# A change to a kernel

A Trainium2 kernel in raw Bass. Each change is traced through the code before it is run; then its result is given, and at the end why.

## The inputs

The reference program's inputs, by name, type and shape:

~~~text
x: float32 [6250, 256]
src: int32 [206250]
dst: int32 [206250]
L0_gnn_W: float32 [256, 256]
L0_gnn_att_src: float32 [4, 64]
L0_gnn_att_dst: float32 [4, 64]
L0_gnn_bias: float32 [256]
L0_ffn_ln_w: float32 [256]
L0_ffn_ln_b: float32 [256]
L0_ffn_W: float32 [256, 256]
L0_ffn_b: float32 [256]
~~~

## The kernel

This version passes the check below. Parts that the changes do not touch are left out, as marked.

~~~python
import concourse.bass as bass
from concourse import mybir
from contextlib import ExitStack
F32 = mybir.dt.float32
I32 = mybir.dt.int32
U32 = mybir.dt.uint32
ALU = mybir.AluOpType
ACT = mybir.ActivationFunctionType
AX = mybir.AxisListType
N, C, H, HID = 6250, 256, 4, 64
E_IN = 206250
P = 128
NT = -(-N // P)
NX = NT + NT % 2
TAIL = N - (NT - 1) * P
NODES = NX * P
ZROW = NT * P
ROW = C + H
T = 8
BE = P * T
NB = -(-E_IN // BE)
EPAD = NB * BE
STEPS = NB - 1 + NT
R = 5
assert STEPS % R == 0
LAG = 3
EL = 125
assert E_IN % EL == 0
EC = E_IN // EL
NEG = -1.0e30
SLOPE = 0.2
EPS = 1e-5
ITERS = 30
CH = 2
NC = NX // CH
U = 5
assert NC % U == 0
HS = 100.0
class Chain:
    def __init__(self, eng, sem, done=0):
        self.eng, self.sem, self.base, self.n, self.reg = eng, sem, done, 0, 0
    def add(self, ins):
        self.n += 1
        return ins.then_inc(self.sem, 1)
    def wait(self):
        self.eng.wait_ge(self.sem, self.reg + (self.base + self.n))
def turns(eng, count, body, chain=None):
    start = chain.n if chain else 0
    body(0)
    if chain:
        per = chain.n - start
        chain.base, chain.n = chain.base + chain.n, 0
    with eng.Fori(1, count) as i:
        if chain:
            chain.reg = (i - 1) * per
        body(i)
    if chain:
        assert chain.n == per
        chain.base, chain.n, chain.reg = chain.base + per * (count - 1), 0, 0
def wait_count(eng, sem, count):
    if isinstance(count, int) and count <= 0:
        return
    eng.wait_ge(sem, count)
def build(nc, x, src, dst, gW, att_src, att_dst, gbias, ln_w, ln_b, fW, fb, out):
    srcp = nc.dram_tensor("srcp", (EPAD,), U32).ap()
    dstp = nc.dram_tensor("dstp", (EPAD + 8,), F32).ap()
    haug = nc.dram_tensor("haug", (NODES, ROW), F32).ap()
    anode = nc.dram_tensor("anode", (NODES, H), F32).ap()
    agg = nc.dram_tensor("agg", (NT * P, ROW), F32).ap()
    with ExitStack() as ctx:
        sb = lambda name, shape, dt=F32: ctx.enter_context(nc.sbuf_tensor(name, shape, dt))
        sem = lambda name: ctx.enter_context(nc.semaphore(name))
        res = dict(
            X=sb("X", [P, NX, C]),
            ident=sb("ident", [P, P]),
            iota_k=sb("iota_k", [P, STEPS]),
            is_last_lane=sb("is_last_lane", [P, T]),
            head_reset=sb("head_reset", [P, T]),
# ... lines 79 to 84 left out
            base_k=sb("base_k", [P, STEPS]),
            first_k=sb("first_k", [P, STEPS]),
            keep_k=sb("keep_k", [P, STEPS]),
            tab_i=sb("tab_i", [1, 3, STEPS], I32),
            WT=sb("WT", [P, 2, C]),
# ... lines 90 to 96 left out
def prepare(nc, sem, res, x, src, dst, gW, att_src, att_dst, gbias, ln_w, ln_b, fW, fb,
            srcp, dstp, haug, anode):
    X, ident, iota_k, mv, rstd, nmr, ve = (res[n] for n in ("X", "ident", "iota_k", "mv", "rstd", "nmr", "ve"))
    bst, half_neg, is_last_lane, head_reset = (res[n] for n in ("bst", "half_neg", "is_last_lane", "head_reset"))
    base_k, first_k, keep_k, tab_i = (res[n] for n in ("base_k", "first_k", "keep_k", "tab_i"))
    WT, b100, gbb = res["WT"], res["b100"], res["gbb"]
    MB = NB - 1 - P
    with ExitStack() as ctx:
        sb = lambda name, shape, dt=F32: ctx.enter_context(nc.sbuf_tensor(name, shape, dt))
        pb = lambda name: ctx.enter_context(nc.psum_tensor(name, [P, 512], F32))
# ... lines 107 to 122 left out
        W = sb("W", [P, 2, C + 2 * H])
# ... lines 124 to 162 left out
        TURN = 2
# ... lines 164 to 211 left out
            def _(pool):
                ch = Chain(pool, s_pprep)
                nc.gpsimd.memset(X[:, NT - 1:NX, :], 0.0)
                nc.gpsimd.memset(padsrc[:, :], 0)
                ch.add(nc.gpsimd.memset(padrow[:, :], 8191.0))
                ch.wait()
                nc.gpsimd.memset(padrow[:, 0:1], -1.0).then_inc(s_pads, 1)
                nc.gpsimd.iota(iota_i[:, :], pattern=[[1, STEPS]], base=0, channel_multiplier=0)
                nc.gpsimd.iota(part_i[:, :], pattern=[[0, 1]], base=0, channel_multiplier=1)
                nc.gpsimd.iota(lane_i[:, :], pattern=[[1, T]], base=0, channel_multiplier=T).then_inc(s_iota, 1)
                nc.gpsimd.memset(ones[:, :], 1.0).then_inc(s_ones, 1)
                ch.add(nc.gpsimd.memset(half_neg[:, :], -0.5))
                ch.wait()
                pool.wait_ge(s_stats, 1)
                ch.add(nc.gpsimd.tensor_tensor(rstd[:, :], ve[:, :], half_neg[:, :], ALU.pow))
                ch.wait()
                ch.add(nc.gpsimd.tensor_tensor(nmr[:, :], rstd[:, :], mv[:, :, 0], ALU.mult))
                ch.wait()
                nc.gpsimd.tensor_scalar(nmr[:, :], nmr[:, :], -1.0, None, ALU.mult).then_inc(s_rstd, 1)
# ... lines 231 to 350 left out
def attend(nc, sem, res, srcp, dstp, haug, anode, agg):
    ident, iota_k, is_last_lane, head_reset = (res[n] for n in ("ident", "iota_k", "is_last_lane", "head_reset"))
    base_k, first_k, keep_k, tab_i = (res[n] for n in ("base_k", "first_k", "keep_k", "tab_i"))
    with ExitStack() as ctx:
        sb = lambda name, shape, dt=F32: ctx.enter_context(nc.sbuf_tensor(name, shape, dt))
        pb = lambda name: ctx.enter_context(nc.psum_tensor(name, [P, 512], F32))
        idx = sb("idx", [P, R, T], U32)
        dw = sb("dw", [P, R, T + 2])
        selfr = sb("selfr", [P, R, ROW])
        an = sb("an", [P, R, H])
        G = sb("G", [P, R, T, ROW])
        acc = sb("acc", [P, R, ROW])
        neq = sb("neq", [P, T + 1])
        ff = sb("ff", [P, T])
        tr = sb("tr", [P, 2 * H])
        rel = sb("rel", [P, T])
        fadd = sb("fadd", [P, H, T])
        onehot = sb("onehot", [P, T, P])
        onehotT = sb("onehotT", [P, T, P])
        sv = sb("sv", [P, H, T])
        seg = sb("seg", [P, H, T])
        ffT = sb("ffT", [H, P])
        run = sb("run", [H, P + 1])
        ent = sb("ent", [P, H, T])
        full = sb("full", [P, H, T])
        lastmax = sb("lastmax", [P, T, H + 1])
        absent = sb("absent", [P, 1])
        mx = sb("mx", [P, 2, H])
        zz = sb("zz", [P, 2, H])
        nodev = sb("nodev", [P, 3, H])
        dal = sb("dal", [P, H])
        alpha = sb("alpha", [P, H])
        scaled = sb("scaled", [P, ROW])
        ez = sb("ez", [P, T, H])
        el = sb("el", [P, T, H])
        ps_ot = [pb(f"ps_ot{i}") for i in range(2)]
        ps_tr = pb("ps_tr")
        ps_in = pb("ps_in")
        ps_mn = pb("ps_mn")
        ps_ex = pb("ps_ex")
        ps_sum = [pb(f"ps_sum{i}") for i in range(2)]
        TH = T // 2
        LOADS = 5
        s_ld = [sem(f"s_ld{u}") for u in range(R)]
        s_g = [sem(f"s_g{u}") for u in range(R)]
        s_st = [sem(f"s_st{u}") for u in range(R)]
        s_onehot = sem("s_onehot")
        s_ot = sem("s_ot")
        s_otc = sem("s_otc")
        s_tr = sem("s_tr")
        s_trT = sem("s_trT")
        s_ffT = sem("s_ffT")
        s_run = sem("s_run")
        s_enter = sem("s_enter")
        s_lastmax = sem("s_lastmax")
        s_mn = sem("s_mn")
        s_nodev = sem("s_nodev")
        s_ex = sem("s_ex")
        s_dal = sem("s_dal")
        s_alpha = sem("s_alpha")
        s_el = sem("s_el")
        s_w = sem("s_w")
        s_msg = sem("s_msg")
        s_sum = sem("s_sum")
        s_acc = sem("s_acc")
        s_datt = sem("s_datt")
        s_patt = sem("s_patt")
        TURNS = STEPS // R
        with nc.Block() as block:
            @block.sync
            def _(sp):
                def load(i, u):
                    k = i * R + u
                    wait_count(sp, s_acc, k + 1 - R)
                    sp.nop(nofuse=True)
                    eb = sp.value_load(tab_i[0:1, 0, bass.ds(k, 1)], min_val=0, max_val=EPAD - BE)
# ... lines 427 to 434 left out
                def store(i, u):
                    k = i * R + u
                    sp.wait_ge(s_acc, k + 1)
                    sp.nop(nofuse=True)
                    if u:
                        sp.wait_ge(s_st[u - 1], (i + 1) * 16)
                    else:
                        wait_count(sp, s_st[R - 1], i * 16)
                    sp.nop(nofuse=True)
                    nb = sp.value_load(tab_i[0:1, 1, bass.ds(k, 1)], min_val=0, max_val=(NT - 1) * P)
                    sp.dma_start(agg[bass.ds(nb, P), :], acc[:, u, :]).then_inc(s_st[u], 16)
                def traffic(i):
                    for u in range(R):
                        load(i, u)
                        if u >= LAG:
                            store(i, u - LAG)
                        elif not isinstance(i, int):
                            store(i - 1, u - LAG + R)
                turns(sp, TURNS, traffic)
                for u in range(R - LAG, R):
                    store(TURNS - 1, u)
                for u in range(R):
                    sp.wait_ge(s_st[u], TURNS * 16)
            @block.gpsimd
            def _(pool):
                def gather(i):
                    for u in range(R):
                        pool.wait_ge(s_ld[u], (i + 1) * (16 * LOADS))
                        pool.nop(nofuse=True)
                        for t in range(T):
                            pool.indirect_dma_start(
                                out=G[:, u, t, :], out_offset=None, in_=haug[:, :],
                                in_offset=bass.IndirectOffsetOnAxis(ap=idx[:, u, t:t + 1], axis=0),
                            ).then_inc(s_g[u], 16)
                turns(pool, TURNS, gather)
            @block.scalar
            def _(act):
                def weights(i):
                    for u in range(R):
                        k = i * R + u
                        act.wait_ge(s_ot, k + 1)
                        for b in range(2):
                            last = nc.scalar.activation(onehotT[:, b * TH:(b + 1) * TH, :],
                                                        ps_ot[b][:, :].rearrange("p (t e) -> p t e", e=P), ACT.Copy)
                        last.then_inc(s_otc, 1)
                        act.wait_ge(s_trT, k + 1)
                        nc.scalar.activation(ffT[:, :], ps_tr[0:H, P:2 * P], ACT.Copy).then_inc(s_ffT, 1)
                        act.wait_ge(s_dal, k + 1)
                        nc.scalar.activation(alpha[:, :], dal[:, :], ACT.Exp).then_inc(s_alpha, 1)
                        act.wait_ge(s_el, k + 1)
                        nc.scalar.activation(G[:, u, :, C:ROW], el[:, :, :], ACT.Exp).then_inc(s_w, 1)
                turns(act, TURNS, weights)
            @block.vector
            def _(dve):
# ... lines 489 to 491 left out
                v.memset(mx[:, :, :], 0.0)
                ch.add(v.memset(acc[:, R - 1, :], 0.0))
                ch.wait()
                def step(i):
                    for u in range(R):
                        k = i * R + u
                        col = bass.ds(k, 1)
                        prev = (u - 1) % R
                        dve.wait_ge(s_ld[u], (i + 1) * (16 * LOADS))
                        v.tensor_tensor(neq[:, :], dw[:, u, 1:T + 2], dw[:, u, 0:T + 1], ALU.not_equal)
                        v.tensor_scalar(ff[:, :], dw[:, u, 1:T + 1], dw[:, u, 0:1], NEG, ALU.not_equal, ALU.mult)
                        v.tensor_scalar(tr[:, H:2 * H], dw[:, u, T:T + 1].to_broadcast([P, H]), dw[:, u, 0:1], NEG,
                                        ALU.not_equal, ALU.mult)
                        v.tensor_scalar(rel[:, :], dw[:, u, 1:T + 1], base_k[:, col], None, ALU.subtract)
                        v.tensor_copy(nodev[:, 2, :], an[:, u, :])
                        v.scalar_tensor_tensor(out=mx[:, 0, :], in0=mx[:, 1, :], scalar=keep_k[:, col],
                                               in1=selfr[:, u, C:ROW], op0=ALU.mult, op1=ALU.add)
                        v.scalar_tensor_tensor(out=scaled[:, 0:C], in0=acc[:, prev, 0:C], scalar=keep_k[:, col],
                                               in1=selfr[:, u, 0:C], op0=ALU.mult, op1=ALU.add)
                        ch.add(v.tensor_scalar(scaled[:, C:ROW], acc[:, prev, C:ROW], keep_k[:, col],
                                               first_k[:, col], ALU.mult, ALU.add))
                        ch.wait()
                        v.scalar_tensor_tensor(out=fadd[:, :, :], in0=neq[:, 0:T].unsqueeze(1).to_broadcast([P, H, T]),
                                               scalar=NEG, in1=head_reset[:, :].unsqueeze(1).to_broadcast([P, H, T]),
                                               op0=ALU.mult, op1=ALU.add)
                        v.tensor_tensor(lastmax[:, :, H], neq[:, 1:T + 1], is_last_lane[:, :], ALU.max)
                        v.tensor_tensor(onehot[:, :, :], rel[:, :].unsqueeze(2).to_broadcast([P, T, P]),
                                        iota_k[:, 0:P].unsqueeze(1).to_broadcast([P, T, P]),
                                        ALU.is_equal).then_inc(s_onehot, 1)
                        dve.wait_ge(s_g[u], (i + 1) * (16 * T))
                        ch.add(v.tensor_copy(sv[:, :, :], G[:, u, :, C:ROW].rearrange("p t h -> p h t")))
                        ch.wait()
                        ch.add(v.tensor_tensor_scan(seg[:, :, :].rearrange("p h t -> p (h t)"),
                                                    fadd[:, :, :].rearrange("p h t -> p (h t)"),
                                                    sv[:, :, :].rearrange("p h t -> p (h t)"), NEG, ALU.add, ALU.max))
                        ch.wait()
                        v.tensor_copy(tr[:, 0:H], seg[:, :, T - 1]).then_inc(s_tr, 1)
                        dve.wait_ge(s_ffT, k + 1)
                        v.tensor_tensor_scan(run[:, 1:P + 1], ffT[:, :], ps_tr[0:H, 0:P], NEG,
                                             ALU.add, ALU.max).then_inc(s_run, 1)
                        dve.wait_ge(s_enter, k + 1)
                        ch.add(v.tensor_tensor(ent[:, :, :], ff[:, :].unsqueeze(1).to_broadcast([P, H, T]),
                                               ps_in[:, 0:H].unsqueeze(2).to_broadcast([P, H, T]), ALU.add))
                        ch.wait()
                        ch.add(v.tensor_tensor(full[:, :, :], seg[:, :, :], ent[:, :, :], ALU.max))
                        ch.wait()
                        v.tensor_tensor(lastmax[:, :, 0:H], full[:, :, :].rearrange("p h t -> p t h"),
                                        lastmax[:, :, H].unsqueeze(2).to_broadcast([P, T, H]),
                                        ALU.mult).then_inc(s_lastmax, 1)
                        dve.wait_ge(s_mn, k + 1)
                        ch.add(v.tensor_scalar(absent[:, :], ps_mn[:, H:H + 1], -1.0, -NEG, ALU.add, ALU.mult))
                        ch.wait()
                        ch.add(v.scalar_tensor_tensor(out=mx[:, 1, :], in0=ps_mn[:, 0:H], scalar=absent[:, :],
                                                      in1=mx[:, 0, :], op0=ALU.add, op1=ALU.max))
                        ch.wait()
                        ch.add(v.tensor_tensor(zz[:, :, :], mx[:, :, :],
                                               nodev[:, 2, :].unsqueeze(1).to_broadcast([P, 2, H]), ALU.add))
                        ch.wait()
                        v.scalar_tensor_tensor(out=nodev[:, 0:2, :], in0=zz[:, :, :], scalar=SLOPE, in1=zz[:, :, :],
                                               op0=ALU.mult, op1=ALU.max).then_inc(s_nodev, 1)
                        dve.wait_ge(s_nodev, k + 1)
                        v.tensor_tensor(dal[:, :], nodev[:, 0, :], nodev[:, 1, :], ALU.subtract).then_inc(s_dal, 1)
                        dve.wait_ge(s_alpha, k + 1)
                        v.tensor_tensor(scaled[:, 0:C].rearrange("p (h f) -> p h f", h=H),
                                        scaled[:, 0:C].rearrange("p (h f) -> p h f", h=H),
                                        alpha[:, :].unsqueeze(2).to_broadcast([P, H, HID]), ALU.mult)
                        ch.add(v.tensor_tensor(scaled[:, C:ROW], scaled[:, C:ROW], alpha[:, :], ALU.mult))
                        dve.wait_ge(s_ex, k + 1)
                        exv = ps_ex[:, 0:T * 2 * H].rearrange("p (t j h) -> p t j h", t=T, j=2)
                        ch.add(v.tensor_tensor(ez[:, :, :], G[:, u, :, C:ROW], exv[:, :, 1, :], ALU.add))
                        ch.wait()
                        ch.add(v.scalar_tensor_tensor(out=el[:, :, :], in0=ez[:, :, :], scalar=SLOPE, in1=ez[:, :, :],
                                                      op0=ALU.mult, op1=ALU.max))
                        ch.wait()
                        ch.add(v.tensor_tensor(ez[:, :, :], el[:, :, :], exv[:, :, 0, :], ALU.subtract))
                        ch.wait()
                        v.tensor_scalar(el[:, :, :], ez[:, :, :], 0.0, None, ALU.min).then_inc(s_el, 1)
                        dve.wait_ge(s_w, k + 1)
                        for b in range(2):
                            gh = G[:, u, b * TH:(b + 1) * TH, 0:C].rearrange("p t (h f) -> p t h f", h=H)
                            v.tensor_tensor(gh, gh, G[:, u, b * TH:(b + 1) * TH, C:ROW].unsqueeze(3)
                                            .to_broadcast([P, TH, H, HID]), ALU.mult).then_inc(s_msg, 1)
                        dve.wait_ge(s_sum, k + 1)
                        wait_count(dve, s_st[u], i * 16)
                        v.tensor_tensor(acc[:, u, :], scaled[:, :], ps_sum[u % 2][:, 0:ROW], ALU.add).then_inc(s_acc, 1)
                        dve.wait_ge(s_acc, k + 1)
                turns(dve, TURNS, step, ch)
            @block.tensor
            def _(pe):
                mm, xp = nc.tensor.matmul, nc.tensor.transpose
                def products(i):
                    for u in range(R):
                        k = i * R + u
                        pe.wait_ge(s_onehot, k + 1)
                        for t in range(T):
                            last = xp(ps_ot[t // TH][:, (t % TH) * P:(t % TH + 1) * P], onehot[:, t, :], ident[:, :])
                        last.then_inc(s_ot, 1)
                        pe.wait_ge(s_tr, k + 1)
                        xp(ps_tr[0:H, 0:P], tr[:, 0:H], ident[:, :])
                        xp(ps_tr[0:H, P:2 * P], tr[:, H:2 * H], ident[:, :]).then_inc(s_trT, 1)
                        pe.wait_ge(s_run, k + 1)
                        mm(ps_in[:, 0:H], run[:, 0:P], ident[0:H, 0:H], start=True, stop=True).then_inc(s_enter, 1)
                        pe.wait_ge(s_lastmax, k + 1)
                        for t in range(T):
                            last = mm(ps_mn[:, 0:H + 1], onehot[:, t, :], lastmax[:, t, :], start=(t == 0), stop=(t == T - 1))
                        last.then_inc(s_mn, 1)
                        pe.wait_ge(s_otc, k + 1)
                        pe.wait_ge(s_nodev, k + 1)
                        for t in range(T):
                            last = mm(ps_ex[:, t * 2 * H:(t + 1) * 2 * H], onehotT[:, t, :],
                                      nodev[:, 1:3, :].rearrange("p j h -> p (j h)"), start=True, stop=True)
                        last.then_inc(s_ex, 1)
                        for t in range(T):
                            if t % TH == 0:
                                pe.wait_ge(s_msg, 2 * k + (t // TH + 1))
                            last = mm(ps_sum[u % 2][:, 0:ROW], onehot[:, t, :], G[:, u, t, :], start=(t == 0), stop=(t == T - 1))
                        last.then_inc(s_sum, 1)
                turns(pe, TURNS, products)
def scan_ffn(nc, sem, res, agg, out):
    X, ident, mv, rstd, nmr, ve, bst, half_neg = (res[n] for n in ("X", "ident", "mv", "rstd", "nmr", "ve", "bst", "half_neg"))
    WT, b100, gbb = res["WT"], res["b100"], res["gbb"]
    QT = 7
    assert NT % QT == 0
    with ExitStack() as ctx:
        sb = lambda name, shape, dt=F32: ctx.enter_context(nc.sbuf_tensor(name, shape, dt))
        pb = lambda name: ctx.enter_context(nc.psum_tensor(name, [P, 512], F32))
# ... lines 618 to 630 left out
        XB = [0, 1, 2, 0, 1]
        XD = [2, 2, 5, 3, 3]
# ... lines 633 to 650 left out
        TURNS = NC // U
        ALL = ITERS * NC
# ... lines 653 to 662 left out
        with nc.Block() as block:
            @block.sync
            def _(sp):
                for b in range(NT // QT):
                    rows = agg[b * QT * P:(b + 1) * QT * P, :]
                    sp.dma_start(Hs[:, b * QT:(b + 1) * QT, :], rows[:, 0:C].rearrange("(t p) c -> p t c", p=P)).then_inc(s_agg, 16)
                sp.dma_start(den[:, :, :], agg[:, C:ROW].rearrange("(t p) h -> p t h", p=P)).then_inc(s_den, 16)
                sp.wait_ge(s_fin, 1)
                sp.dma_start(out[0:(NT - 1) * P, :].rearrange("(t p) c -> p t c", p=P), X[:, 0:NT - 1, :]).then_inc(s_out, 16)
                sp.dma_start(out[(NT - 1) * P:N, :], X[0:TAIL, NT - 1, :]).then_inc(s_out, 16)
                sp.wait_ge(s_out, 32)
# ... lines 674 to 723 left out
            def _(dve):
# ... lines 725 to 784 left out
                LEAD = 3
# ... lines 786 to 832 left out
def kernel(x, src, dst, L0_gnn_W, L0_gnn_att_src, L0_gnn_att_dst, L0_gnn_bias,
# ... lines 834 to 845 left out
    args = [nc.dram_tensor(n, a.shape, mybir.dt.from_np(a.dtype), kind="ExternalInput").ap() for n, a in arrays.items()]
    out = nc.dram_tensor("out", (N, C), F32, kind="ExternalOutput").ap()
# ... lines 848 to 850 left out
~~~

## The check

Each version is built for the chip and then run in the instruction-level simulator with its race detector on. The run must end, and the outputs must be finite and agree with the reference within bounds. A version can fail by a data race, a semaphore race, a deadlock, NaN or inf, wrong values, a read of memory that it has not written, or a refusal by the build. The simulator fills memory that was never written with NaN and refuses most reads of bytes that still belong to an earlier tile.

## Change 1, to the kernel above

~~~diff
--- before.py
+++ after.py
@@ -23,7 +23,7 @@
 STEPS = NB - 1 + NT
 R = 5
 assert STEPS % R == 0
-LAG = 3
+LAG = R
 EL = 125
 assert E_IN % EL == 0
 EC = E_IN // EL
@@ -44,19 +44,20 @@
         return ins.then_inc(self.sem, 1)
     def wait(self):
         self.eng.wait_ge(self.sem, self.reg + (self.base + self.n))
-def turns(eng, count, body, chain=None):
-    start = chain.n if chain else 0
-    body(0)
+def turns(eng, count, body, chain=None, written=1):
+    for i in range(written):
+        start = chain.n if chain else 0
+        body(i)
     if chain:
         per = chain.n - start
         chain.base, chain.n = chain.base + chain.n, 0
-    with eng.Fori(1, count) as i:
+    with eng.Fori(written, count) as i:
         if chain:
-            chain.reg = (i - 1) * per
+            chain.reg = (i - written) * per
         body(i)
     if chain:
         assert chain.n == per
-        chain.base, chain.n, chain.reg = chain.base + per * (count - 1), 0, 0
+        chain.base, chain.n, chain.reg = chain.base + per * (count - written), 0, 0
 def wait_count(eng, sem, count):
     if isinstance(count, int) and count <= 0:
         return
@@ -351,50 +352,58 @@
 def attend(nc, sem, res, srcp, dstp, haug, anode, agg):
     ident, iota_k, is_last_lane, head_reset = (res[n] for n in ("ident", "iota_k", "is_last_lane", "head_reset"))
     base_k, first_k, keep_k, tab_i = (res[n] for n in ("base_k", "first_k", "keep_k", "tab_i"))
+    BF16 = mybir.dt.bfloat16
     with ExitStack() as ctx:
         sb = lambda name, shape, dt=F32: ctx.enter_context(nc.sbuf_tensor(name, shape, dt))
-        pb = lambda name: ctx.enter_context(nc.psum_tensor(name, [P, 512], F32))
+        pb = lambda name, w=512, dt=F32: ctx.enter_context(nc.psum_tensor(name, [P, w], dt))
         idx = sb("idx", [P, R, T], U32)
         dw = sb("dw", [P, R, T + 2])
         selfr = sb("selfr", [P, R, ROW])
         an = sb("an", [P, R, H])
         G = sb("G", [P, R, T, ROW])
         acc = sb("acc", [P, R, ROW])
-        neq = sb("neq", [P, T + 1])
-        ff = sb("ff", [P, T])
-        tr = sb("tr", [P, 2 * H])
-        rel = sb("rel", [P, T])
-        fadd = sb("fadd", [P, H, T])
-        onehot = sb("onehot", [P, T, P])
-        onehotT = sb("onehotT", [P, T, P])
-        sv = sb("sv", [P, H, T])
-        seg = sb("seg", [P, H, T])
+        neq = sb("neq", [P, R, T + 1])
+        ff = sb("ff", [P, R, T])
+        tr = sb("tr", [P, R, 2 * H])
+        rel = sb("rel", [P, R, T])
+        fadd = sb("fadd", [P, R, H * T])
+        onehot_b = sb("onehot_b", [P, R, T, P], BF16)
+        onehot = sb("onehot", [P, R, T, P])
+        onehotT = sb("onehotT", [P, R, T, P])
+        ident_b = sb("ident_b", [P, P], BF16)
+        sv = sb("sv", [P, R, H * T])
+        seg = sb("seg", [P, R, H * T])
         ffT = sb("ffT", [H, P])
         run = sb("run", [H, P + 1])
-        ent = sb("ent", [P, H, T])
-        full = sb("full", [P, H, T])
-        lastmax = sb("lastmax", [P, T, H + 1])
-        absent = sb("absent", [P, 1])
-        mx = sb("mx", [P, 2, H])
-        zz = sb("zz", [P, 2, H])
-        nodev = sb("nodev", [P, 3, H])
-        dal = sb("dal", [P, H])
-        alpha = sb("alpha", [P, H])
-        scaled = sb("scaled", [P, ROW])
-        ez = sb("ez", [P, T, H])
-        el = sb("el", [P, T, H])
-        ps_ot = [pb(f"ps_ot{i}") for i in range(2)]
+        ent = sb("ent", [P, R, H, T])
+        full = sb("full", [P, R, H, T])
+        lastmax = sb("lastmax", [P, R, T, H + 1])
+        absent = sb("absent", [P, R])
+        mx = sb("mx", [P, R, 2, H])
+        zz = sb("zz", [P, R, 2, H])
+        nodev = sb("nodev", [P, R, 3, H])
+        dal = sb("dal", [P, R, H])
+        alpha = sb("alpha", [P, R, H])
+        scaled = sb("scaled", [P, R, ROW])
+        ez = sb("ez", [P, R, T, H])
+        lz = sb("lz", [P, R, T, H])
+        el = sb("el", [P, R, T, H])
+        TH = T // 2
+        ps_ot = [pb(f"ps_ot{i}", TH * P, BF16) for i in range(2)]
         ps_tr = pb("ps_tr")
         ps_in = pb("ps_in")
         ps_mn = pb("ps_mn")
         ps_ex = pb("ps_ex")
-        ps_sum = [pb(f"ps_sum{i}") for i in range(2)]
-        TH = T // 2
+        SB = 2
+        ps_sum = [pb(f"ps_sum{i}") for i in range(SB)]
+        SD = [(u - max(v for v in range(u - R, u) if (v % R) % SB == u % SB)) for u in range(R)]
         LOADS = 5
         s_ld = [sem(f"s_ld{u}") for u in range(R)]
         s_g = [sem(f"s_g{u}") for u in range(R)]
         s_st = [sem(f"s_st{u}") for u in range(R)]
+        s_identb = sem("s_identb")
         s_onehot = sem("s_onehot")
+        s_onehotf = sem("s_onehotf")
         s_ot = sem("s_ot")
         s_otc = sem("s_otc")
         s_tr = sem("s_tr")
@@ -414,8 +423,25 @@
         s_sum = sem("s_sum")
         s_acc = sem("s_acc")
         s_datt = sem("s_datt")
-        s_patt = sem("s_patt")
         TURNS = STEPS // R
+        def back(i, u, lag):
+            if u >= lag:
+                return i, u - lag
+            return (i - 1, u - lag + R) if not (isinstance(i, int) and i == 0) else None
+        def schedule(stages):
+            def body(i):
+                for u in range(R):
+                    for stage, lag in stages:
+                        at = back(i, u, lag)
+                        if at:
+                            stage(*at)
+            return body
+        def drain(stages, first=0):
+            for extra in range(max(lag for _, lag in stages)):
+                for stage, lag in stages:
+                    if lag > extra:
+                        k = STEPS + extra - lag
+                        stage(k // R, k % R)
         with nc.Block() as block:
             @block.sync
             def _(sp):
@@ -443,170 +469,209 @@
                     sp.nop(nofuse=True)
                     nb = sp.value_load(tab_i[0:1, 1, bass.ds(k, 1)], min_val=0, max_val=(NT - 1) * P)
                     sp.dma_start(agg[bass.ds(nb, P), :], acc[:, u, :]).then_inc(s_st[u], 16)
-                def traffic(i):
-                    for u in range(R):
-                        load(i, u)
-                        if u >= LAG:
-                            store(i, u - LAG)
-                        elif not isinstance(i, int):
-                            store(i - 1, u - LAG + R)
-                turns(sp, TURNS, traffic)
-                for u in range(R - LAG, R):
-                    store(TURNS - 1, u)
+                stages = [(load, 0), (store, LAG)]
+                turns(sp, TURNS, schedule(stages), written=2)
+                drain(stages)
                 for u in range(R):
                     sp.wait_ge(s_st[u], TURNS * 16)
             @block.gpsimd
             def _(pool):
-                def gather(i):
-                    for u in range(R):
-                        pool.wait_ge(s_ld[u], (i + 1) * (16 * LOADS))
-                        pool.nop(nofuse=True)
-                        for t in range(T):
-                            pool.indirect_dma_start(
-                                out=G[:, u, t, :], out_offset=None, in_=haug[:, :],
-                                in_offset=bass.IndirectOffsetOnAxis(ap=idx[:, u, t:t + 1], axis=0),
-                            ).then_inc(s_g[u], 16)
-                turns(pool, TURNS, gather)
+                def gather(i, u):
+                    pool.wait_ge(s_ld[u], (i + 1) * (16 * LOADS))
+                    pool.nop(nofuse=True)
+                    for t in range(T):
+                        pool.indirect_dma_start(
+                            out=G[:, u, t, :], out_offset=None, in_=haug[:, :],
+                            in_offset=bass.IndirectOffsetOnAxis(ap=idx[:, u, t:t + 1], axis=0),
+                        ).then_inc(s_g[u], 16)
+                turns(pool, TURNS, schedule([(gather, 0)]))
             @block.scalar
             def _(act):
-                def weights(i):
-                    for u in range(R):
-                        k = i * R + u
-                        act.wait_ge(s_ot, k + 1)
-                        for b in range(2):
-                            last = nc.scalar.activation(onehotT[:, b * TH:(b + 1) * TH, :],
-                                                        ps_ot[b][:, :].rearrange("p (t e) -> p t e", e=P), ACT.Copy)
-                        last.then_inc(s_otc, 1)
-                        act.wait_ge(s_trT, k + 1)
-                        nc.scalar.activation(ffT[:, :], ps_tr[0:H, P:2 * P], ACT.Copy).then_inc(s_ffT, 1)
-                        act.wait_ge(s_dal, k + 1)
-                        nc.scalar.activation(alpha[:, :], dal[:, :], ACT.Exp).then_inc(s_alpha, 1)
-                        act.wait_ge(s_el, k + 1)
-                        nc.scalar.activation(G[:, u, :, C:ROW], el[:, :, :], ACT.Exp).then_inc(s_w, 1)
-                turns(act, TURNS, weights)
+                def flags(i, u):
+                    act.wait_ge(s_trT, i * R + (u + 1))
+                    nc.scalar.activation(ffT[:, :], ps_tr[0:H, P:2 * P], ACT.Copy).then_inc(s_ffT, 1)
+                def onehots(i, u):
+                    k = i * R + u
+                    act.wait_ge(s_onehot, k + 1)
+                    nc.scalar.activation(onehot[:, u, :, :], onehot_b[:, u, :, :], ACT.Copy).then_inc(s_onehotf, 1)
+                    act.wait_ge(s_ot, k + 1)
+                    for b in range(2):
+                        last = nc.scalar.activation(onehotT[:, u, b * TH:(b + 1) * TH, :],
+                                                    ps_ot[b][:, :].rearrange("p (t e) -> p t e", e=P), ACT.Copy)
+                    last.then_inc(s_otc, 1)
+                def rescale(i, u):
+                    act.wait_ge(s_dal, i * R + (u + 1))
+                    nc.scalar.activation(alpha[:, u, :], dal[:, u, :], ACT.Exp).then_inc(s_alpha, 1)
+                def weights(i, u):
+                    act.wait_ge(s_el, i * R + (u + 1))
+                    nc.scalar.activation(G[:, u, :, C:ROW], el[:, u, :, :], ACT.Exp).then_inc(s_w, 1)
+                stages = [(flags, 1), (onehots, 0), (rescale, 2), (weights, 2)]
+                turns(act, TURNS, schedule(stages), written=2)
+                drain(stages)
             @block.vector
             def _(dve):
                 ch = Chain(dve, s_datt)
                 v = nc.vector
                 v.memset(run[:, :], NEG)
-                v.memset(mx[:, :, :], 0.0)
+                v.memset(mx[:, R - 1, :, :], 0.0)
+                v.tensor_copy(ident_b[:, :], ident[:, :]).then_inc(s_identb, 1)
                 ch.add(v.memset(acc[:, R - 1, :], 0.0))
                 ch.wait()
-                def step(i):
-                    for u in range(R):
-                        k = i * R + u
-                        col = bass.ds(k, 1)
-                        prev = (u - 1) % R
-                        dve.wait_ge(s_ld[u], (i + 1) * (16 * LOADS))
-                        v.tensor_tensor(neq[:, :], dw[:, u, 1:T + 2], dw[:, u, 0:T + 1], ALU.not_equal)
-                        v.tensor_scalar(ff[:, :], dw[:, u, 1:T + 1], dw[:, u, 0:1], NEG, ALU.not_equal, ALU.mult)
-                        v.tensor_scalar(tr[:, H:2 * H], dw[:, u, T:T + 1].to_broadcast([P, H]), dw[:, u, 0:1], NEG,
-                                        ALU.not_equal, ALU.mult)
-                        v.tensor_scalar(rel[:, :], dw[:, u, 1:T + 1], base_k[:, col], None, ALU.subtract)
-                        v.tensor_copy(nodev[:, 2, :], an[:, u, :])
-                        v.scalar_tensor_tensor(out=mx[:, 0, :], in0=mx[:, 1, :], scalar=keep_k[:, col],
-                                               in1=selfr[:, u, C:ROW], op0=ALU.mult, op1=ALU.add)
-                        v.scalar_tensor_tensor(out=scaled[:, 0:C], in0=acc[:, prev, 0:C], scalar=keep_k[:, col],
-                                               in1=selfr[:, u, 0:C], op0=ALU.mult, op1=ALU.add)
-                        ch.add(v.tensor_scalar(scaled[:, C:ROW], acc[:, prev, C:ROW], keep_k[:, col],
-                                               first_k[:, col], ALU.mult, ALU.add))
-                        ch.wait()
-                        v.scalar_tensor_tensor(out=fadd[:, :, :], in0=neq[:, 0:T].unsqueeze(1).to_broadcast([P, H, T]),
-                                               scalar=NEG, in1=head_reset[:, :].unsqueeze(1).to_broadcast([P, H, T]),
-                                               op0=ALU.mult, op1=ALU.add)
-                        v.tensor_tensor(lastmax[:, :, H], neq[:, 1:T + 1], is_last_lane[:, :], ALU.max)
-                        v.tensor_tensor(onehot[:, :, :], rel[:, :].unsqueeze(2).to_broadcast([P, T, P]),
-                                        iota_k[:, 0:P].unsqueeze(1).to_broadcast([P, T, P]),
-                                        ALU.is_equal).then_inc(s_onehot, 1)
-                        dve.wait_ge(s_g[u], (i + 1) * (16 * T))
-                        ch.add(v.tensor_copy(sv[:, :, :], G[:, u, :, C:ROW].rearrange("p t h -> p h t")))
-                        ch.wait()
-                        ch.add(v.tensor_tensor_scan(seg[:, :, :].rearrange("p h t -> p (h t)"),
-                                                    fadd[:, :, :].rearrange("p h t -> p (h t)"),
-                                                    sv[:, :, :].rearrange("p h t -> p (h t)"), NEG, ALU.add, ALU.max))
-                        ch.wait()
-                        v.tensor_copy(tr[:, 0:H], seg[:, :, T - 1]).then_inc(s_tr, 1)
-                        dve.wait_ge(s_ffT, k + 1)
-                        v.tensor_tensor_scan(run[:, 1:P + 1], ffT[:, :], ps_tr[0:H, 0:P], NEG,
-                                             ALU.add, ALU.max).then_inc(s_run, 1)
-                        dve.wait_ge(s_enter, k + 1)
-                        ch.add(v.tensor_tensor(ent[:, :, :], ff[:, :].unsqueeze(1).to_broadcast([P, H, T]),
-                                               ps_in[:, 0:H].unsqueeze(2).to_broadcast([P, H, T]), ALU.add))
-                        ch.wait()
-                        ch.add(v.tensor_tensor(full[:, :, :], seg[:, :, :], ent[:, :, :], ALU.max))
-                        ch.wait()
-                        v.tensor_tensor(lastmax[:, :, 0:H], full[:, :, :].rearrange("p h t -> p t h"),
-                                        lastmax[:, :, H].unsqueeze(2).to_broadcast([P, T, H]),
-                                        ALU.mult).then_inc(s_lastmax, 1)
-                        dve.wait_ge(s_mn, k + 1)
-                        ch.add(v.tensor_scalar(absent[:, :], ps_mn[:, H:H + 1], -1.0, -NEG, ALU.add, ALU.mult))
-                        ch.wait()
-                        ch.add(v.scalar_tensor_tensor(out=mx[:, 1, :], in0=ps_mn[:, 0:H], scalar=absent[:, :],
-                                                      in1=mx[:, 0, :], op0=ALU.add, op1=ALU.max))
-                        ch.wait()
-                        ch.add(v.tensor_tensor(zz[:, :, :], mx[:, :, :],
-                                               nodev[:, 2, :].unsqueeze(1).to_broadcast([P, 2, H]), ALU.add))
-                        ch.wait()
-                        v.scalar_tensor_tensor(out=nodev[:, 0:2, :], in0=zz[:, :, :], scalar=SLOPE, in1=zz[:, :, :],
-                                               op0=ALU.mult, op1=ALU.max).then_inc(s_nodev, 1)
-                        dve.wait_ge(s_nodev, k + 1)
-                        v.tensor_tensor(dal[:, :], nodev[:, 0, :], nodev[:, 1, :], ALU.subtract).then_inc(s_dal, 1)
-                        dve.wait_ge(s_alpha, k + 1)
-                        v.tensor_tensor(scaled[:, 0:C].rearrange("p (h f) -> p h f", h=H),
-                                        scaled[:, 0:C].rearrange("p (h f) -> p h f", h=H),
-                                        alpha[:, :].unsqueeze(2).to_broadcast([P, H, HID]), ALU.mult)
-                        ch.add(v.tensor_tensor(scaled[:, C:ROW], scaled[:, C:ROW], alpha[:, :], ALU.mult))
-                        dve.wait_ge(s_ex, k + 1)
-                        exv = ps_ex[:, 0:T * 2 * H].rearrange("p (t j h) -> p t j h", t=T, j=2)
-                        ch.add(v.tensor_tensor(ez[:, :, :], G[:, u, :, C:ROW], exv[:, :, 1, :], ALU.add))
-                        ch.wait()
-                        ch.add(v.scalar_tensor_tensor(out=el[:, :, :], in0=ez[:, :, :], scalar=SLOPE, in1=ez[:, :, :],
-                                                      op0=ALU.mult, op1=ALU.max))
-                        ch.wait()
-                        ch.add(v.tensor_tensor(ez[:, :, :], el[:, :, :], exv[:, :, 0, :], ALU.subtract))
-                        ch.wait()
-                        v.tensor_scalar(el[:, :, :], ez[:, :, :], 0.0, None, ALU.min).then_inc(s_el, 1)
-                        dve.wait_ge(s_w, k + 1)
-                        for b in range(2):
-                            gh = G[:, u, b * TH:(b + 1) * TH, 0:C].rearrange("p t (h f) -> p t h f", h=H)
-                            v.tensor_tensor(gh, gh, G[:, u, b * TH:(b + 1) * TH, C:ROW].unsqueeze(3)
-                                            .to_broadcast([P, TH, H, HID]), ALU.mult).then_inc(s_msg, 1)
-                        dve.wait_ge(s_sum, k + 1)
-                        wait_count(dve, s_st[u], i * 16)
-                        v.tensor_tensor(acc[:, u, :], scaled[:, :], ps_sum[u % 2][:, 0:ROW], ALU.add).then_inc(s_acc, 1)
-                        dve.wait_ge(s_acc, k + 1)
-                turns(dve, TURNS, step, ch)
+                def one_hots(i, u):
+                    k = i * R + u
+                    dve.wait_ge(s_ld[u], (i + 1) * (16 * LOADS))
+                    ch.add(v.tensor_scalar(rel[:, u, :], dw[:, u, 1:T + 1], base_k[:, bass.ds(k, 1)], None, ALU.subtract))
+                    v.tensor_tensor(neq[:, u, :], dw[:, u, 1:T + 2], dw[:, u, 0:T + 1], ALU.not_equal)
+                    ch.add(v.tensor_scalar(ff[:, u, :], dw[:, u, 1:T + 1], dw[:, u, 0:1], NEG, ALU.not_equal, ALU.mult))
+                    v.tensor_scalar(tr[:, u, H:2 * H], dw[:, u, T:T + 1].to_broadcast([P, H]), dw[:, u, 0:1], NEG,
+                                    ALU.not_equal, ALU.mult)
+                    ch.wait()
+                    v.tensor_tensor(onehot_b[:, u, :, :], rel[:, u, :].unsqueeze(2).to_broadcast([P, T, P]),
+                                    iota_k[:, 0:P].unsqueeze(1).to_broadcast([P, T, P]),
+                                    ALU.is_equal).then_inc(s_onehot, 1)
+                    v.scalar_tensor_tensor(out=fadd[:, u, :].rearrange("p (h t) -> p h t", h=H),
+                                           in0=neq[:, u, 0:T].unsqueeze(1).to_broadcast([P, H, T]),
+                                           scalar=NEG, in1=head_reset[:, :].unsqueeze(1).to_broadcast([P, H, T]),
+                                           op0=ALU.mult, op1=ALU.add)
+                    ch.add(v.tensor_tensor(lastmax[:, u, :, H], neq[:, u, 1:T + 1], is_last_lane[:, :], ALU.max))
+                def segment_max(i, u):
+                    dve.wait_ge(s_g[u], (i + 1) * (16 * T))
+                    ch.add(v.tensor_copy(sv[:, u, :].rearrange("p (h t) -> p h t", h=H),
+                                         G[:, u, :, C:ROW].rearrange("p t h -> p h t")))
+                    ch.wait()
+                    ch.add(v.tensor_tensor_scan(seg[:, u, :], fadd[:, u, :], sv[:, u, :], NEG, ALU.add, ALU.max))
+                    ch.wait()
+                    v.tensor_copy(tr[:, u, 0:H], seg[:, u, :].rearrange("p (h t) -> p h t", h=H)[:, :, T - 1]).then_inc(s_tr, 1)
+                def over_partitions(i, u):
+                    dve.wait_ge(s_ffT, i * R + (u + 1))
+                    v.tensor_tensor_scan(run[:, 1:P + 1], ffT[:, :], ps_tr[0:H, 0:P], NEG,
+                                         ALU.add, ALU.max).then_inc(s_run, 1)
+                def segment_ends(i, u):
+                    dve.wait_ge(s_enter, i * R + (u + 1))
+                    ch.add(v.tensor_tensor(ent[:, u, :, :], ff[:, u, :].unsqueeze(1).to_broadcast([P, H, T]),
+                                           ps_in[:, 0:H].unsqueeze(2).to_broadcast([P, H, T]), ALU.add))
+                    ch.wait()
+                    ch.add(v.tensor_tensor(full[:, u, :, :], seg[:, u, :].rearrange("p (h t) -> p h t", h=H),
+                                           ent[:, u, :, :], ALU.max))
+                    ch.wait()
+                    v.tensor_tensor(lastmax[:, u, :, 0:H], full[:, u, :, :].rearrange("p h t -> p t h"),
+                                    lastmax[:, u, :, H].unsqueeze(2).to_broadcast([P, T, H]),
+                                    ALU.mult).then_inc(s_lastmax, 1)
+                def node_max(i, u):
+                    k = i * R + u
+                    prev = (u - 1) % R
+                    dve.wait_ge(s_mn, k + 1)
+                    ch.add(v.tensor_scalar(absent[:, u:u + 1], ps_mn[:, H:H + 1], -1.0, -NEG, ALU.add, ALU.mult))
+                    ch.add(v.scalar_tensor_tensor(out=mx[:, u, 0, :], in0=mx[:, prev, 1, :], scalar=keep_k[:, bass.ds(k, 1)],
+                                                  in1=selfr[:, u, C:ROW], op0=ALU.mult, op1=ALU.add))
+                    v.tensor_copy(nodev[:, u, 2, :], an[:, u, :])
+                    ch.wait()
+                    ch.add(v.scalar_tensor_tensor(out=mx[:, u, 1, :], in0=ps_mn[:, 0:H], scalar=absent[:, u:u + 1],
+                                                  in1=mx[:, u, 0, :], op0=ALU.add, op1=ALU.max))
+                    ch.wait()
+                    ch.add(v.tensor_tensor(zz[:, u, :, :], mx[:, u, :, :],
+                                           an[:, u, :].unsqueeze(1).to_broadcast([P, 2, H]), ALU.add))
+                    ch.wait()
+                    v.scalar_tensor_tensor(out=nodev[:, u, 0:2, :], in0=zz[:, u, :, :], scalar=SLOPE, in1=zz[:, u, :, :],
+                                           op0=ALU.mult, op1=ALU.max).then_inc(s_nodev, 1)
+                    dve.wait_ge(s_nodev, k + 1)
+                    v.tensor_tensor(dal[:, u, :], nodev[:, u, 0, :], nodev[:, u, 1, :], ALU.subtract).then_inc(s_dal, 1)
+                def logits(i, u):
+                    dve.wait_ge(s_ex, i * R + (u + 1))
+                    exv = ps_ex[:, 0:T * 2 * H].rearrange("p (t j h) -> p t j h", t=T, j=2)
+                    ch.add(v.tensor_tensor(ez[:, u, :, :], G[:, u, :, C:ROW], exv[:, :, 1, :], ALU.add))
+                    ch.wait()
+                    ch.add(v.scalar_tensor_tensor(out=lz[:, u, :, :], in0=ez[:, u, :, :], scalar=SLOPE, in1=ez[:, u, :, :],
+                                                  op0=ALU.mult, op1=ALU.max))
+                    ch.wait()
+                    ch.add(v.tensor_tensor(ez[:, u, :, :], lz[:, u, :, :], exv[:, :, 0, :], ALU.subtract))
+                    ch.wait()
+                    v.tensor_scalar(el[:, u, :, :], ez[:, u, :, :], 0.0, None, ALU.min).then_inc(s_el, 1)
+                def messages(b):
+                    def half(i, u):
+                        dve.wait_ge(s_w, i * R + (u + 1))
+                        gh = G[:, u, b * TH:(b + 1) * TH, 0:C].rearrange("p t (h f) -> p t h f", h=H)
+                        v.tensor_tensor(gh, gh, G[:, u, b * TH:(b + 1) * TH, C:ROW].unsqueeze(3)
+                                        .to_broadcast([P, TH, H, HID]), ALU.mult).then_inc(s_msg, 1)
+                    return half
+                def rescaled(i, u):
+                    k = i * R + u
+                    prev = (u - 1) % R
+                    keep, first = keep_k[:, bass.ds(k, 1)], first_k[:, bass.ds(k, 1)]
+                    v.scalar_tensor_tensor(out=scaled[:, u, 0:C], in0=acc[:, prev, 0:C], scalar=keep,
+                                           in1=selfr[:, u, 0:C], op0=ALU.mult, op1=ALU.add)
+                    ch.add(v.tensor_scalar(scaled[:, u, C:ROW], acc[:, prev, C:ROW], keep, first, ALU.mult, ALU.add))
+                    dve.wait_ge(s_alpha, k + 1)
+                    dve.nop(nofuse=True)
+                    ch.wait()
+                    v.tensor_tensor(scaled[:, u, 0:C].rearrange("p (h f) -> p h f", h=H),
+                                    scaled[:, u, 0:C].rearrange("p (h f) -> p h f", h=H),
+                                    alpha[:, u, :].unsqueeze(2).to_broadcast([P, H, HID]), ALU.mult)
+                    ch.add(v.tensor_tensor(scaled[:, u, C:ROW], scaled[:, u, C:ROW], alpha[:, u, :], ALU.mult))
+                def running_sums(i, u):
+                    k = i * R + u
+                    dve.wait_ge(s_sum, k + 1)
+                    wait_count(dve, s_st[u], i * 16)
+                    v.tensor_tensor(acc[:, u, :], scaled[:, u, :], ps_sum[u % SB][:, 0:ROW], ALU.add).then_inc(s_acc, 1)
+                stages = [(segment_max, 1), (segment_ends, 2), (running_sums, 4), (messages(0), 3),
+                          (over_partitions, 1), (one_hots, 0), (node_max, 2), (messages(1), 3), (rescaled, 3), (logits, 2)]
+                turns(dve, TURNS, schedule(stages), ch, written=2)
+                drain(stages)
             @block.tensor
             def _(pe):
                 mm, xp = nc.tensor.matmul, nc.tensor.transpose
-                def products(i):
-                    for u in range(R):
+                def transposed_onehots(i, u):
+                    k = i * R + u
+                    pe.wait_ge(s_onehot, k + 1)
+                    wait_count(pe, s_otc, k)
+                    for t in range(T):
+                        last = xp(ps_ot[t // TH][:, (t % TH) * P:(t % TH + 1) * P], onehot_b[:, u, t, :], ident_b[:, :])
+                    last.then_inc(s_ot, 1)
+                def last_values(i, u):
+                    k = i * R + u
+                    pe.wait_ge(s_tr, k + 1)
+                    wait_count(pe, s_run, k)
+                    xp(ps_tr[0:H, 0:P], tr[:, u, 0:H], ident[:, :])
+                    xp(ps_tr[0:H, P:2 * P], tr[:, u, H:2 * H], ident[:, :]).then_inc(s_trT, 1)
+                def entering(i, u):
+                    k = i * R + u
+                    pe.wait_ge(s_run, k + 1)
+                    wait_count(pe, s_lastmax, k)
+                    mm(ps_in[:, 0:H], run[:, 0:P], ident[0:H, 0:H], start=True, stop=True).then_inc(s_enter, 1)
+                def block_max(i, u):
+                    k = i * R + u
+                    pe.wait_ge(s_onehotf, k + 1)
+                    pe.wait_ge(s_lastmax, k + 1)
+                    wait_count(pe, s_nodev, k)
+                    for t in range(T):
+                        last = mm(ps_mn[:, 0:H + 1], onehot[:, u, t, :], lastmax[:, u, t, :], start=(t == 0), stop=(t == T - 1))
+                    last.then_inc(s_mn, 1)
+                def at_edges(i, u):
+                    k = i * R + u
+                    pe.wait_ge(s_otc, k + 1)
+                    pe.wait_ge(s_nodev, k + 1)
+                    wait_count(pe, s_el, k)
+                    for t in range(T):
+                        last = mm(ps_ex[:, t * 2 * H:(t + 1) * 2 * H], onehotT[:, u, t, :],
+                                  nodev[:, u, 1:3, :].rearrange("p j h -> p (j h)"), start=True, stop=True)
+                    last.then_inc(s_ex, 1)
+                def sums(b):
+                    def half(i, u):
                         k = i * R + u
-                        pe.wait_ge(s_onehot, k + 1)
-                        for t in range(T):
-                            last = xp(ps_ot[t // TH][:, (t % TH) * P:(t % TH + 1) * P], onehot[:, t, :], ident[:, :])
-                        last.then_inc(s_ot, 1)
-                        pe.wait_ge(s_tr, k + 1)
-                        xp(ps_tr[0:H, 0:P], tr[:, 0:H], ident[:, :])
-                        xp(ps_tr[0:H, P:2 * P], tr[:, H:2 * H], ident[:, :]).then_inc(s_trT, 1)
-                        pe.wait_ge(s_run, k + 1)
-                        mm(ps_in[:, 0:H], run[:, 0:P], ident[0:H, 0:H], start=True, stop=True).then_inc(s_enter, 1)
-                        pe.wait_ge(s_lastmax, k + 1)
-                        for t in range(T):
-                            last = mm(ps_mn[:, 0:H + 1], onehot[:, t, :], lastmax[:, t, :], start=(t == 0), stop=(t == T - 1))
-                        last.then_inc(s_mn, 1)
-                        pe.wait_ge(s_otc, k + 1)
-                        pe.wait_ge(s_nodev, k + 1)
-                        for t in range(T):
-                            last = mm(ps_ex[:, t * 2 * H:(t + 1) * 2 * H], onehotT[:, t, :],
-                                      nodev[:, 1:3, :].rearrange("p j h -> p (j h)"), start=True, stop=True)
-                        last.then_inc(s_ex, 1)
-                        for t in range(T):
-                            if t % TH == 0:
-                                pe.wait_ge(s_msg, 2 * k + (t // TH + 1))
-                            last = mm(ps_sum[u % 2][:, 0:ROW], onehot[:, t, :], G[:, u, t, :], start=(t == 0), stop=(t == T - 1))
-                        last.then_inc(s_sum, 1)
-                turns(pe, TURNS, products)
+                        if b == 0:
+                            wait_count(pe, s_acc, k + 1 - SD[u])
+                        pe.wait_ge(s_msg, 2 * k + (b + 1))
+                        for t in range(b * TH, (b + 1) * TH):
+                            last = mm(ps_sum[u % SB][:, 0:ROW], onehot[:, u, t, :], G[:, u, t, :],
+                                      start=(t == 0), stop=(t == T - 1))
+                        if b:
+                            last.then_inc(s_sum, 1)
+                    return half
+                pe.wait_ge(s_identb, 1)
+                stages = [(last_values, 1), (block_max, 2), (sums(0), 3), (entering, 1), (transposed_onehots, 0),
+                          (at_edges, 2), (sums(1), 3)]
+                turns(pe, TURNS, schedule(stages), written=2)
+                drain(stages)
 def scan_ffn(nc, sem, res, agg, out):
     X, ident, mv, rstd, nmr, ve, bst, half_neg = (res[n] for n in ("X", "ident", "mv", "rstd", "nmr", "ve", "bst", "half_neg"))
     WT, b100, gbb = res["WT"], res["b100"], res["gbb"]
~~~

### Trace

1. The diff, in order.
- `LAG = R`: stores trail loads by 5 steps.
- `turns` gains `written`; the chain's base and register term follow it.
- Buffers: most work tiles get an R dimension. New are `onehot_b` and `ident_b` (bf16) and `lz`. `ps_ot` becomes bf16 [128,512]. `SB`, `SD`, `s_identb` and `s_onehotf` are added, and `s_patt` goes.
- `back`, `schedule` and `drain` are new.
- Sync, gpsimd and scalar are recast as stages.
- Vector becomes ten stages with lags 0 to 4. The closing `dve.wait_ge(s_acc, k + 1)` goes.
- Tensor becomes seven stages with waits before each PSUM reuse.

2. Constants. NB = 202, NT = 49, STEPS = 250, TURNS = 50. Two turns are written out and 48 are looped, on every engine but gpsimd. In `drain`, `k = 250 + extra - lag`; lag 4 gives 246, 247, 248, 249 and lag 5 gives 245 to 249. No step is lost or repeated.

3. Chain counts. Turn 0 runs fewer stages than turn 1. Does `per` pick the short one? `start` is reassigned for each written turn, so `per` is turn 1's count. The base takes both, `reg = (i - 2) * per`, and the exit adds `per * 48`. Users with `written=1` get the old arithmetic.

4. `back` at i=0 drops a stage whose step would be negative. With lag 5, `u >= 5` never holds, so it gives `(i - 1, u)`. The loop starts at i=2, so no runtime count is negative.

5. Slot reuse by loads. `load(k)` waits `s_acc >= k-4`, so step k-5 is summed. Its matmuls over `G[:, u]`, its `rescaled` and its `at_edges` came before that on the chain of waits. `gather(k)` follows `s_ld`, so `G`, `dw`, `selfr`, `an` and the one-hot slots are free. Stores: `store(k-5)` follows `load(k)`, and `running_sums(k)` waits `s_st[u] >= i*16`, which that store supplies four bodies before it is needed.

6. Deadlock, middle body j. Vector's `segment_ends(j-2)` needs `entering(j-2)` from PE body j-1. `over_partitions(j-1)` needs `last_values(j-1)`, first on PE, then `flags(j-1)`, first on ACT. `node_max(j-2)` needs `block_max(j-2)`, which needs `segment_ends(j-2)`, earlier on vector. `logits(j-2)` needs `at_edges(j-2)`, behind `transposed_onehots(j)` and hence `one_hots(j)`, earlier on vector, and `sums(0)(j-3)`, fed by `messages(0)(j-3)`, also earlier. No cycle.

7. PSUM reuse. `ps_ot` waits `s_otc >= k`; `ps_tr` waits `s_run >= k`; `ps_in` waits `s_lastmax >= k`; `ps_mn` waits `s_nodev >= k`; `ps_ex` waits `s_el >= k`. Each is the last reader of the previous step. `SD` for u = 0..4 is 1, 3, 2, 2, 2. Steps 4 and 5 both use bank slot 0, and `SD[0]=1` makes step 5 wait `s_acc >= 5`, the reader of step 4. The interleaved groups are in other tensors; if the two 1 KiB `ps_ot` tensors share a bank they are written and read under one wait pair.

8. `run` and `ffT` stay single. `over_partitions(k)` overwrites `run` after `s_ffT`, which follows `last_values(k)`, issued after `entering(k-1)`; the Trainium skill's TensorE page says matmuls complete in order. `flags(k)` follows `s_trT`, behind `s_run >= k`. Closed.

9. Operands. The one-hot transposes have bf16 input, identity and output; the PSUM page says that transposes write the input dtype. `ident_b` is written before `s_identb`, which PE waits for. The outputs are 0 or 1, exact in bf16. Space: X 51200, G 41600, the two fp32 one-hots 40960, bf16 one-hots 10240, and `scaled`, `acc`, `selfr` 15600 come to 159600 bytes; the printed small tiles and tables add under 20 KiB. That is well below 208 KiB, apart from unseen lines.

10. Vector's own read-after-write, steady state. The Trainium skill's VectorE page says the per-op DRAIN does not make a same-engine read-after-write safe; a wait or an explicit drain between the two orders it. `rescaled(j-3)` reads `acc` from `running_sums(j-4)`: between them `one_hots(j)` does `ch.add` then `ch.wait()`, and in-order completion covers the sum. `running_sums(j-4)` reads `scaled` written by `rescaled(j-4)` in body j-1: `logits(j-3)` follows there with three `ch.wait()`. Both are ordered while those stages exist.

11. Do these intermediate waits survive the drain?
- extra 0: `running_sums(246)`, then `node_max(248)` waits before `rescaled(247)`, and `logits(248)` follows.
- extra 1: `running_sums(247)`, `node_max(249)` waits, `rescaled(248)`, `logits(249)` waits.
- extra 2: only lags above 2 remain: `running_sums(248)`, `messages(0)(249)`, `messages(1)(249)`, `rescaled(249)`.
- extra 3: `running_sums(249)`.

12. At extra 2, `running_sums(248)` writes `acc[:, 3, :]`, incrementing `s_acc`. The messages wait only `s_w >= 250`, which depends on `s_el` of step 249, raised in extra 1. Then `rescaled(249)` reads `acc[:, prev, ...]`, prev = 3, before its own `ch.wait()`. Nothing on vector has waited for `s_acc` 249; the removed line did so. Could an alpha wait help? It stands after the read.

13. At extra 3, `running_sums(249)` reads `scaled[:, 4, :]`, written by the two multiplies directly before it. Its waits are `s_sum >= 250` and `s_st[4] >= 784`. `s_sum` 250 needs `s_msg >= 500`, from `messages(1)(249)`, issued before `rescaled(249)`. `s_st[4]` 784 belongs to step 244. Neither implies the multiplies are complete, and the final `ch.add` has no `ch.wait()` after it. This pair is adjacent, the shape the VectorE page measured as stale.

14. Remaining places. `mx[:, prev, 1]` is covered by waits inside the preceding `node_max`. `dal` follows its own `s_nodev` wait. `ez` and `lz` alternate under waits. At startup `acc[:, 4]` and `mx[:, 4]` are set before the first `ch.wait()`.

15. Weighing. The main loop is ordered, and space, counts and PSUM look sound. The epilogue drops the stages whose chain waits had incidentally ordered `acc` and `scaled`, leaving two unordered read-after-writes on vector at steps 248 and 249. They occur on every schedule of the printed code. The forecast is a data race, first on `acc[:, 3, :]` and then on `scaled[:, 4, :]`; the reservation is whether the detector counts same-engine pairs, which the code's chain waits suggest.

Verdict before the run: it fails with a data race (chance of passing: 14 in 100).

### Result

The version failed with a data race.

~~~text
RaceCondition: Single-core race (core 0)
READ(acc) without proper synchronization with prior op WRITE(acc) which is DVE instruction #8247, but this READ is only synchronized with DVE instructions through #8246.
Prior Instruction I-3135 : DVE TensorTensor wait:S[s_st3]>=784 out=[dt.float32@acc_set+780:[[1300, 128], [1, 260]]] in=[dt.float32@scaled_set+780:[[1300, 128], [1, 260]], dt.float32@ps_sum1_set:[[512, 128], [1, 260]]] op=AluOpType.add  update:S[s_acc]++1
Current Instruction I-3140 : DVE TensorScalarPtr out=[dt.float32@scaled_set+1040:[[1300, 128], [1, 256]]] in=[dt.float32@acc_set+780:[[1300, 128], [1, 256]], dt.float32@keep_k_set+249:[[250, 128], [1, 1]], dt.float32@selfr_set+1040:[[1300, 128], [1, 256]]] op0=AluOpType.mult reverse0=False op1=AluOpType.add reverse1=False apply_transpose=False is_tensor_scalar_addr=False is_scalar_tensor_tensor=True is_tensor_tensor_scan=False negate_second_output=False 
~~~

## Trying a fix

Step 12 found this: I-3135 is `running_sums(248)`, DVE #8247, writing `acc[:, 3, :]`; I-3140, the first instruction of `rescaled(249)`, reads it while synchronized only through #8246. Step 13's `scaled[:, 4, :]` pair has the same slip. Both readers need their own wait, since `drain` removes the incidental ones.

~~~diff
--- before.py
+++ after.py
@@ -599,4 +599,5 @@
                     prev = (u - 1) % R
                     keep, first = keep_k[:, bass.ds(k, 1)], first_k[:, bass.ds(k, 1)]
+                    wait_count(dve, s_acc, k)
                     v.scalar_tensor_tensor(out=scaled[:, u, 0:C], in0=acc[:, prev, 0:C], scalar=keep,
                                            in1=selfr[:, u, 0:C], op0=ALU.mult, op1=ALU.add)
@@ -611,4 +612,5 @@
                 def running_sums(i, u):
                     k = i * R + u
+                    ch.wait()
                     dve.wait_ge(s_sum, k + 1)
                     wait_count(dve, s_st[u], i * 16)
~~~

Before `rescaled(k)`, vector has issued sums 0 to k-1, so `s_acc >= k` is reachable and orders `acc`. At k = 0 it is skipped and the startup wait serves. `ch.wait()` covers both multiplies into `scaled` and adds no increment, so `per` holds. No space changes. The remaining risk is a fault after step 249, or three successive waits before one instruction, which `at_edges` already uses; passing is likely. Chance of passing: 88 in 100.

The patched version passed the check.

The run confirms that the two waits together pass the check; the patched version was not run on a chip. No run tested either wait alone, so the `ch.wait()` for `scaled`, which the code requires, is not proven by its own failure. The patch cures the fault. In the loop both waits repeat order that other stages' chain waits already give, so no overlap or part of the change is given up.

## Why change 1 failed

The rule, from the message, is that program order on Vector does not count: a read must be synchronized with the prior write. In the loop, the `ch.add` and `ch.wait()` in `one_hots` supplied that. Before the change, `dve.wait_ge(s_acc, k + 1)` followed each sum.

Harm to a chip from the reported pair is unclear: the Trainium skill's VectorE page says one intervening Vector op removed the stale reads, and the two multiplies of `messages` intervene here. The unreported `scaled` pair has none between its second multiply and the sum; only the time that the `s_sum` and `s_st[4]` waits happen to take separates them, and nothing makes that enough (not run).

The trace in hindsight. The forecast was right, by the true cause: steps 11 and 12 decided it.

Step 7 says of the PSUM waits "Each is the last reader of the previous step". That is false for `s_lastmax`, `s_nodev` and `s_el`: the incrementing instruction reads no PSUM; it only follows the reader through `ch.wait()`. The ordering holds.

Step 9's space sum counted printed tiles only and set the unseen lines aside. The result settles step 15's doubt for Vector: same-engine pairs on Vector are checked. Step 13's `scaled` race was not reported, since the run stopped earlier; the patched version orders it with `ch.wait()`.

To carry over. When a loop is software-pipelined, walk the epilogue stage by stage: a same-engine write and read ordered only by another stage's chain wait lose that order once `drain` drops the stage.
